# Double-buffered table tile, regrouped PSUM and reordered engine steps in the node stage, weight-load waits, and a new split of the final scaling

A Trainium2 kernel in raw Bass, reviewed for correctness before it was run.

## The reference

~~~python
import numpy as np
import jax
import jax.numpy as jnp
def _softmax(x, axis=-1):
    return jax.nn.softmax(x, axis=axis)
def _gelu(x):
    return jax.nn.gelu(x, approximate=True)
def _silu(x):
    return jax.nn.silu(x)
def _sigmoid(x):
    return jax.nn.sigmoid(x)
def _layernorm(x, axis=-1, eps=1e-05):
    m = jnp.mean(x, axis=axis, keepdims=True)
    v = jnp.var(x, axis=axis, keepdims=True)
    return (x - m) / jnp.sqrt(v + eps)
def _scatter_add(tgt, idx, src, axis=0):
    return tgt.at[idx].add(src)
def _segment_sum(src, seg, n):
    return jax.ops.segment_sum(src, seg, n)
kernel_name = 'mk_gnn_ffn_d1_gnn_r8_6fe119'
def setup_inputs(seed: int=0):
    np.random.seed(seed)
    _w = jnp.asarray
    def _rec_inputs():
        import jax
        import jax.numpy as jnp
        _gk = jax.random.key(seed)
        x = -0.0002117 + 1 * jax.random.normal(jax.random.fold_in(_gk, 1), (6250, 256), jnp.float32)
        src = jax.random.randint(jax.random.fold_in(_gk, 2), (200000,), 0, 6250, jnp.int32)
        dst = jax.random.randint(jax.random.fold_in(_gk, 3), (200000,), 0, 6250, jnp.int32)
        _o = jnp.argsort(dst, stable=True)
        src = src[_o]
        dst = dst[_o]
        edge_attr_2 = jax.random.uniform(jax.random.fold_in(_gk, 11), (200000, 2), jnp.float32, 0.0, 1)
        return (x, src, dst, edge_attr_2)
    x, src, dst, edge_attr_2 = _rec_inputs()
    def _L0_gnn_setup():
        import jax, jax.numpy as jnp
        import numpy as np
        N_NODES = 12500
        N_EDGES = 200000
        IN_FEATS = 256
        OUT_FEATS = 64
        NUM_HEADS = 4
        key = jax.random.key(seed)
        k_h, k_adj, k_dir, k_wf, k_wr, k_af = jax.random.split(key, 6)
        h = jax.random.normal(k_h, (N_NODES, IN_FEATS), dtype=jnp.float32)
        adj = jax.random.randint(k_adj, (2, N_EDGES), 0, N_NODES, dtype=jnp.int64)
        bit = jax.random.randint(k_dir, (N_EDGES,), 0, 2).astype(jnp.float32)
        direction = jnp.stack([bit, 1.0 - bit], axis=1)
        s_w = float(np.sqrt(6.0 / (IN_FEATS + OUT_FEATS)))
        s_a = float(np.sqrt(6.0 / (NUM_HEADS + OUT_FEATS)))
        W_forward = jax.random.uniform(k_wf, (OUT_FEATS, IN_FEATS), jnp.float32, -s_w, s_w)
        W_reverse = jax.random.uniform(k_wr, (OUT_FEATS, IN_FEATS), jnp.float32, -s_w, s_w)
        attn_forward = jax.random.uniform(k_af, (1, NUM_HEADS, OUT_FEATS), jnp.float32, -s_a, s_a)
        return {'h': h, 'adj': adj, 'direction': direction, 'W_forward': W_forward, 'W_reverse': W_reverse, 'attn_forward': attn_forward}
    _L0_gnn_all = _L0_gnn_setup()
    _L0_gnn_in = {k: v for k, v in _L0_gnn_all.items() if k in ('W_forward', 'W_reverse', 'attn_forward')}
    del _L0_gnn_all
    def _L0_ffn_setup():
        import jax, jax.numpy as jnp
        import numpy as np
        B, S, H, F, E, K = (8, 512, 256, 512, 16, 2)
        EPS = 1e-05
        key = jax.random.key(seed)
        ks = jax.random.split(key, 9)
        sc = 0.02
        return {'x': jax.random.normal(ks[0], (B, S, H), dtype=jnp.float32), 'gate_w': jax.random.normal(ks[1], (H, E), dtype=jnp.float32) * sc, 'gate_b': jnp.zeros((E,), dtype=jnp.float32), 'w1': jax.random.normal(ks[2], (E, H, F), dtype=jnp.float32) * sc, 'b1': jnp.zeros((E, F), dtype=jnp.float32), 'w2': jax.random.normal(ks[3], (E, F, H), dtype=jnp.float32) * sc, 'b2': jnp.zeros((E, H), dtype=jnp.float32), 'gamma': jnp.ones((H,), dtype=jnp.float32), 'beta': jnp.zeros((H,), dtype=jnp.float32)}
    _L0_ffn_all = _L0_ffn_setup()
    _L0_ffn_in = {k: v for k, v in _L0_ffn_all.items() if k in ('gate_w', 'gate_b', 'w1', 'b1', 'w2', 'b2', 'gamma', 'beta')}
    del _L0_ffn_all
    return {'x': x, 'src': src, 'dst': dst, 'edge_attr_2': edge_attr_2, 'L0_gnn_W_forward': _L0_gnn_in['W_forward'], 'L0_gnn_W_reverse': _L0_gnn_in['W_reverse'], 'L0_gnn_attn_forward': _L0_gnn_in['attn_forward'], 'L0_ffn_gate_w': _L0_ffn_in['gate_w'], 'L0_ffn_gate_b': _L0_ffn_in['gate_b'], 'L0_ffn_w1': _L0_ffn_in['w1'], 'L0_ffn_b1': _L0_ffn_in['b1'], 'L0_ffn_w2': _L0_ffn_in['w2'], 'L0_ffn_b2': _L0_ffn_in['b2'], 'L0_ffn_gamma': _L0_ffn_in['gamma'], 'L0_ffn_beta': _L0_ffn_in['beta']}
def reference(x, src, dst, edge_attr_2, L0_gnn_W_forward, L0_gnn_W_reverse, L0_gnn_attn_forward, L0_ffn_gate_w, L0_ffn_gate_b, L0_ffn_w1, L0_ffn_b1, L0_ffn_w2, L0_ffn_b2, L0_ffn_gamma, L0_ffn_beta):
    import jax
    import jax.numpy as jnp
    def _L0_gnn_ref(h, adj, direction, W_forward, W_reverse, attn_forward):
        import jax, jax.numpy as jnp
        import numpy as np
        N_NODES = 12500
        N_EDGES = 200000
        IN_FEATS = 256
        OUT_FEATS = 64
        NUM_HEADS = 4
        N = h.shape[0]
        H = attn_forward.shape[1]
        h_fwd = h @ W_forward.T
        h_rev = h @ W_reverse.T
        src, dst = (adj[0], adj[1])
        messages = h_fwd[src] * direction[:, 0:1] + h_rev[src] * direction[:, 1:2]
        scores = jnp.einsum('ef,hf->eh', messages, attn_forward[0])
        scores = jax.nn.leaky_relu(scores, negative_slope=0.2)
        exp_scores = jnp.exp(scores - scores.max(axis=0, keepdims=True))
        sum_exp = jax.ops.segment_sum(exp_scores, dst, num_segments=N)
        norm = exp_scores / (sum_exp[dst] + 1e-10)
        outs = [jax.ops.segment_sum(messages * norm[:, hd:hd + 1], dst, num_segments=N) for hd in range(H)]
        out = jnp.stack(outs, axis=1)
        return out.reshape(N, -1)
    def _L0_ffn_ref(x, gate_w, gate_b, w1, b1, w2, b2, gamma, beta):
        import jax, jax.numpy as jnp
        import numpy as np
        B, S, H, F, E, K = (8, 512, 256, 512, 16, 2)
        EPS = 1e-05
        gate_logits = x @ gate_w + gate_b
        topk_vals, topk_idx = jax.lax.top_k(gate_logits, K)
        topk_w = jax.nn.softmax(topk_vals, axis=-1)
        h = jax.nn.relu(jnp.einsum('bsh,ehf->bsef', x, w1) + b1)
        expert_out = jnp.einsum('bsef,efh->bseh', h, w2) + b2
        sel = jnp.take_along_axis(expert_out, topk_idx[:, :, :, None], axis=2)
        moe = jnp.sum(topk_w[..., None] * sel, axis=2)
        y = x + moe
        mu = jnp.mean(y, axis=-1, keepdims=True)
        var = jnp.var(y, axis=-1, keepdims=True)
        return (y - mu) / jnp.sqrt(var + EPS) * gamma + beta
    edge_index = jnp.stack([src, dst])
    x = x + _L0_gnn_ref(_layernorm(x, axis=-1), edge_index, edge_attr_2, L0_gnn_W_forward, L0_gnn_W_reverse, L0_gnn_attn_forward)
    x = x + _L0_ffn_ref(_layernorm(x, axis=-1)[None], L0_ffn_gate_w, L0_ffn_gate_b, L0_ffn_w1, L0_ffn_b1, L0_ffn_w2, L0_ffn_b2, L0_ffn_gamma, L0_ffn_beta)[0]
    return x
_drawn_inputs = setup_inputs
def setup_inputs(seed=0):
    import zlib
    import numpy as np
    out = dict(_drawn_inputs(seed))
    spreads = {'L0_ffn_gate_b': (0.0, 0.1),
     'L0_ffn_b1': (0.0, 0.759),
     'L0_ffn_b2': (0.0, 0.1),
     'L0_ffn_gamma': (1.0, 0.2),
     'L0_ffn_beta': (0.0, 0.1)}
    factors = {}
    for name, (base, spread) in spreads.items():
        noise = np.random.default_rng([zlib.crc32(name.encode()), seed]).standard_normal(out[name].shape)
        drawn = base * np.exp(spread * noise) if base else spread * noise
        out[name] = jnp.asarray(drawn.astype(out[name].dtype))
    for name, factor in factors.items():
        out[name] = (out[name] * factor).astype(out[name].dtype)
    return out
~~~

## The kernel before

This version passed the check below.

Parts that the change does not touch are left out, as marked.

~~~python
from contextlib import ExitStack
import concourse.bass as bass
from concourse import mybir
F32 = mybir.dt.float32
BF16 = mybir.dt.bfloat16
I32 = mybir.dt.int32
U32 = mybir.dt.uint32
ALU = mybir.AluOpType
ACT = mybir.ActivationFunctionType
AX = mybir.AxisListType
ds = bass.ds
P = 128
N = 6250
D = 256
HD = 64
HEADS = 4
NT = -(-N // P)
NP = NT * P
LAST = N - (NT - 1) * P
U = 7
NG = NT // U
assert NG * U == NT and NG % 2 == 1
EDGES = 200000
K = 8
CHUNK = K * P
RING = 4
EARLY = 2
NCH = -(-EDGES // (CHUNK * RING)) * RING
NIT = NCH // RING
W = 64
WSH = 6
EXTRA = 8192
MAXWIN = NP // W
COLS = HD + HEADS
ROW = 2 * COLS
NCB = NCH // 2
assert NCB <= P
E = 16
F = 512
KC = D // P
FC = F // P
R5 = 4
LEAST = -(-2 * N // P // R5)
assert LEAST >= 3
NJ = (2 * N + E * (P - 1)) // P + 1
NJ += -NJ % R5
CAP = -(-(N + P) // P) * P
SLOTS = E * CAP + P
XROW = D + 2
G2 = 2 * NT
STEPS = 5
CONSTANTS = 13
FAR = 1.0e6
LN_EPS = 1e-5
HEADROOM = 40.0
def after(eng, sem, count):
    if isinstance(count, int) and count <= 0:
        return
    eng.wait_ge(sem, count)
def settle(eng, turns):
    eng.sem_inc(turns, 1)
def reuse(u, depth, unroll):
    d = 1
    while ((u - d) % unroll) % depth != u % depth:
        d += 1
    return d
def groups(eng, step, last_apart=True):
    step(0)
    with eng.Fori(1, NG - 1) as i:
        step(i)
    step(NG - 1)
def alternate(eng, step):
    step(0, 0, 0)
    step(1, 1, 0)
# ... lines 75 to 78 left out
def build(nc, x, src, dst, attr, w_fwd, w_rev, w_fwd_t, w_rev_t, attn_t, gate_w, gate_b,
          w1, b1, w2, b2, gamma, beta, out):
    table = nc.dram_tensor("node_table", (NP, ROW), F32).ap()
    dispatched = nc.dram_tensor("dispatched", (SLOTS, XROW), F32).ap()
    expert_rows = nc.dram_tensor("expert_rows", (2 * NP, D), F32).ap()
    residual = nc.dram_tensor("residual", (NP, D), F32).ap()
    with ExitStack() as whole:
        def tensors(ctx):
            def sb(name, shape, dt=F32):
                return ctx.enter_context(nc.sbuf_tensor(name, shape, dt))
            def ps(name, shape, dt=F32):
                return ctx.enter_context(nc.psum_tensor(name, shape, dt))
            def sem(name):
                return ctx.enter_context(nc.semaphore(name))
# ... lines 93 to 109 left out
            acc = gsb("acc", [P, 2, NP + W])
            acc_e = gsb("acc_e", [HEADS, NP + W])
            run_max = gsb("run_max", [P, K, HEADS])
            neg_shift = gsb("neg_shift", [P, 1])
            stage_edges(nc, tensors, locals())
            stage_nodes(nc, tensors, locals())
        with ExitStack() as moe:
            msb, _, _ = tensors(moe)
            stage_experts(nc, tensors, locals())
def stage_edges(nc, tensors, g):
    x, src, dst, attr, table, dispatched = (g[n] for n in ("x", "src", "dst", "attr", "table", "dispatched"))
    ident, ones, eps, iota_w, token_rows, acc, acc_e, run_max, neg_shift = (
        g[n] for n in ("ident", "ones", "eps", "iota_w", "token_rows", "acc", "acc_e", "run_max", "neg_shift"))
    with ExitStack() as edges:
        esb, _, esem = tensors(edges)
# ... lines 125 to 137 left out
        with ExitStack() as ctx:
# ... lines 139 to 142 left out
            w_all = sb("w_all", [P, KC, ROW])
            stats = sb("stats", [P, U, 6])
            mv = sb("mv", [P, U, 2])
            rstd = sb("rstd", [P, U])
            xn = sb("xn", [P, U, D])
            xn_t = sb("xn_t", [P, 2, KC, P])
            tab = sb("tab", [P, U, ROW])
            tab_max = sb("tab_max", [P, 2, HEADS])
            ten = sb("ten", [P, 10])
            ten_max = sb("ten_max", [10, 1])
            lohi = sb("lohi", [P, 2, NCH])
            lohi_c = sb("lohi_c", [P, 4])
            row = sb("row", [1, 4, NCH])
# ... lines 156 to 173 left out
            s_xt = sem("xn_transposed")
            s_xtc = sem("xn_t_copied")
            s_tab = sem("table_tile_done")
            s_tabc = sem("table_tile_copied")
            s_max = sem("table_max_taken")
            s_big = sem("group_max_taken")
            s_stored = sem("table_stored")
            s_ws = sem("score_weights_done")
            s_wsc = sem("score_weights_copied")
            s_lohi = sem("chunk_ranges")
            s_lohit = sem("chunk_ranges_transposed")
            s_lohic = sem("chunk_columns")
            s_rows = sem("chunk_rows")
# ... lines 187 to 195 left out
            with nc.Block() as block:
                @block.sync
                def _(sp):
                    for d, (nat, tr) in enumerate(((g["w_fwd"], g["w_fwd_t"]), (g["w_rev"], g["w_rev_t"]))):
                        sp.dma_start(w_nat[:, d, :], nat).then_inc(s_w, 16)
                        sp.dma_start(w_all[:, :, d * COLS:d * COLS + HD],
                                     tr.rearrange("(c p) f -> p c f", p=P)).then_inc(s_w, 16)
                    sp.dma_start(attn_sb[:, :], g["attn_t"]).then_inc(s_w, 16)
                    xv = x.rearrange("(g u p) d -> g p u d", p=P, u=U)
                    for i in range(NG):
# ... lines 206 to 213 left out
                def _(pool):
                    pool.memset(ident[:, :], 0.0).then_inc(s_init, 1)
                    pool.wait_ge(s_init, 1)
                    pool.affine_select(out=ident[:, :], in_=ident[:, :], compare_op=ALU.not_equal, fill=1.0,
                                       base=0, pattern=[[-1, P]], channel_multiplier=1).then_inc(s_ident, 1)
                    pool.memset(ones[:, :], 1.0).then_inc(s_ident, 1)
                    pool.iota(iota_w[:, :], pattern=[[1, W]], base=0, channel_multiplier=0,
                              allow_small_or_imprecise_dtypes=True).then_inc(s_ident, 1)
                    pool.memset(acc_e[:, :], 0.0)
                    pool.memset(acc[:, :, :], 0.0)
                    pool.wait_ge(s_stored, 16 * NG)
                    for s in range(EARLY):
                        pool.wait_ge(index_ready[s], 16)
                        gather(pool, s)
                @block.scalar
                def _(act):
                    def copy(t, u):
                        act.wait_ge(s_xt, t + 1)
                        after(act, s_tab, t - reuse(u, 2, U) + 1)
                        act.activation(xn_t[:, u % 2, :, :], p_xt[:, u % 2, 0:D].rearrange("p (c n) -> p c n", c=KC),
                                       ACT.Copy).then_inc(s_xtc, 1)
                    def table_copy(t, u, i):
                        act.wait_ge(s_tab, t + 1)
                        if u == 0 and not (isinstance(i, int) and i == 0):
                            act.wait_ge(s_stored, i * 16)
                            act.wait_ge(s_max, i)
                        act.activation(tab[:, u, :], p_tab[:, u % 2, 0:ROW], ACT.Copy).then_inc(s_tabc, 1)
                    act.wait_ge(s_eps, 1)
                    def deviation(i):
                        act.wait_ge(s_mv, i + 1)
                        act.activation(rstd[:, :], mv[:, :, 1], ACT.Sqrt, bias=eps[:, 0:1]).then_inc(s_rstd, 1)
                    tv = table.rearrange("(g u p) c -> g p u c", p=P, u=U)
                    def step(i):
                        for u in range(U):
                            copy(i * U + u, u)
                            if u:
                                table_copy(i * U + u - 1, u - 1, i)
                            if u == U - 3 and not (isinstance(i, int) and i == NG - 1):
                                act.wait_ge(s_xn, (i + 1) * U)
                                deviation(i + 1)
                        table_copy(i * U + U - 1, U - 1, i)
                        act.wait_ge(s_tabc, (i + 1) * U)
                        act.dma_start(tv[i] if isinstance(i, int) else
                                      tv[ds(i, 1)].rearrange("g p u c -> (g p) u c"), tab[:, :, :])\
                           .then_inc(s_stored, 16)
                    deviation(0)
                    groups(act, step)
                @block.tensor
                def _(pe):
                    pe.wait_ge(s_w, 5 * 16)
                    for d in range(2):
                        for c in range(KC):
                            last = pe.matmul(p_a[:, (2 * d + c) * HEADS:(2 * d + c + 1) * HEADS],
# ... lines 267 to 297 left out
                    pe.wait_ge(s_ten, 3)
                    pe.transpose(p_d[0:10, 0:P], ten[:, :], ident[:, :]).then_inc(s_tent, 1)
                    pe.wait_ge(s_lohic, 2)
                    for q in range(4):
# ... lines 302 to 304 left out
                    pe.wait_ge(s_tenc, 1)
                    pe.transpose(p_d[0:1, P:P + 10], ten_max[:, :], ident[0:10, 0:10]).then_inc(s_tenr, 1)
                    pe.wait_ge(s_first, 1)
                    pe.matmul(p_c[:, 0:NCH], ones[0:1, :], row[:, 0, :], start=True, stop=True).then_inc(s_firstb, 1)
                    pe.wait_ge(s_shift, 1)
                    pe.matmul(p_d[:, 2 * P:2 * P + 1], ones[0:1, :], small[0:1, 9:10], start=True,
                              stop=True).then_inc(s_shiftb, 1)
                @block.vector
                def _(dve):
# ... lines 314 to 324 left out
                        last = dve.tensor_copy(w_all[:, :, d * COLS + HD:(d + 1) * COLS],
                                               p_a[:, 2 * d * HEADS:2 * (d + 1) * HEADS]
                                               .rearrange("p (c h) -> p c h", c=KC))
                    last.then_inc(s_wsc, 1)
                    link(dve.memset(stats[:, :, :], 0.0))
                    base = done[0]
                    def step(i):
                        n = base + 2 * i
                        dve.wait_ge(s_x, 16 * (i + 1))
                        for u in range(U):
                            last = dve.bn_stats(stats[:, u, :], token_rows[:, ds(i * U + u, 1), 0:D]
                                                .rearrange("p a d -> p (a d)"))
                        last.then_inc(s_chain, 1)
                        dve.wait_ge(s_chain, n + 1)
                        settle(dve, turns)
                        for u in range(U):
                            last = dve.bn_aggr(mv[:, u, :], stats[:, u, :])
                        last.then_inc(s_mv, 1)
                        dve.wait_ge(s_rstd, i + 1)
                        dve.reciprocal(rstd[:, :], rstd[:, :]).then_inc(s_chain, 1)
                        dve.wait_ge(s_chain, n + 2)
                        for u in range(U):
                            after(dve, s_xt, (i - 1) * U + u + 1)
                            dve.tensor_scalar(xn[:, u, :], token_rows[:, ds(i * U + u, 1), 0:D]
                                              .rearrange("p a d -> p (a d)"),
                                              mv[:, u, 0:1], rstd[:, u:u + 1], ALU.subtract, ALU.mult)\
                               .then_inc(s_xn, 1)
                    def largest(i):
                        dve.wait_ge(s_tabc, (i + 1) * U)
                        after(dve, s_max, i)
                        scores = tab[:, :, :].rearrange("p u (d c) -> p d c u", d=2)[:, :, HD:COLS, :]
                        dve.tensor_reduce(ten[:, 0:8].rearrange("p (d h) -> p d h", d=2), scores, AX.X, ALU.max,
                                          apply_absolute_value=True).then_inc(s_big, 1)
                        dve.wait_ge(s_big, i + 1)
                        dve.tensor_tensor(tab_max[:, :, :], tab_max[:, :, :],
                                          ten[:, 0:8].rearrange("p (d h) -> p d h", d=2), ALU.max).then_inc(s_max, 1)
                    step(0)
                    with dve.Fori(1, NG) as i:
                        step(i)
                        largest(i - 1)
                    largest(NG - 1)
                    done[0] = base + 2 * NG
                    dve.wait_ge(s_edge, 32)
                    link(dve.tensor_copy(dst_rel[:, :], dst_i[:, :]))
                    by_chunk = dst_rel[:, :].rearrange("p (c k) -> p c k", k=K)
                    dve.tensor_reduce(lohi[:, 0, :], by_chunk, AX.X, ALU.min).then_inc(s_lohi, 1)
                    dve.tensor_reduce(lohi[:, 1, :], by_chunk, AX.X, ALU.max).then_inc(s_lohi, 1)
                    dve.wait_ge(s_max, NG)
                    dve.tensor_copy(ten[:, 0:8], tab_max[:, :, :].rearrange("p d h -> p (d h)")).then_inc(s_ten, 1)
                    for d in range(2):
                        dve.tensor_reduce(ten[:, 8 + d:9 + d], attr_all[:, d, :], AX.X, ALU.max,
                                          apply_absolute_value=True).then_inc(s_ten, 1)
                    dve.wait_ge(s_lohit, 1)
                    parts = p_a[0:NCB, :].rearrange("p (m b q) -> p m b q", m=2, b=2)
# ... lines 379 to 410 left out
        with ExitStack() as ctx:
# ... lines 412 to 433 left out
            x_summed = sem("extra_window_summed")
            def chunks(eng, begin, step, begun=0):
                loaded = begin(0)
                for s in range(begun, RING):
                    step(s, s, 0, loaded)
                with eng.Fori(1, NIT) as it:
                    loaded = begin(it)
                    for s in range(RING):
                        step(it * RING + s, s, it, loaded)
            def load(eng, ap, most):
                return nc.values_load_multi_w_load_instructions(
                    ap, engines=[eng.engine], min_val=0, max_val=most)[1]
# ... lines 446 to 454 left out
            with nc.Block() as block:
                @block.sync
                def _(sp):
                    def step(c, s, it, _):
                        after(sp, gathered[s], 16 * K * it)
                        sp.dma_start(index[:, s, :], src[c] if isinstance(c, int)
                                     else src[ds(c, 1)].rearrange("a p k -> (a p) k")).then_inc(index_ready[s], 16)
                    chunks(sp, lambda it: None, step, RING)
                @block.gpsimd
# ... lines 464 to 564 left out
def stage_nodes(nc, tensors, g):
# ... lines 566 to 570 left out
    G = 2 * U
    with ExitStack() as ctx:
# ... lines 573 to 614 left out
        cmp = sb("cmp", [P, NJ, E])
        start = sb("start", [P, NJ])
        turn_f = sb("turn_f", [P, NJ // R5])
        turns_f = sb("turns_f", [P, 1])
        row_f = sb("row_f", [P, NJ])
        gap = sb("gap", [P, NT])
        p_g = ps("p_g", [P, 2, 512])
        p_t = ps("p_t", [P, 2, 512])
        p_l = ps("p_l", [P, 512])
        p_e = ps("p_e", [P, 512])
        p_s = ps("p_s", [P, 512])
        p_n = ps("p_n", [P, 2, 256])
        s_in = sem("router_loaded")
        s_hm = sem("head_max_ready")
        s_hmt = sem("head_max_transposed")
        s_top = sem("score_max_ready")
        s_eps = sem("eps_scaled")
        s_diag = sem("eps_diagonal")
        s_epsb = sem("eps_broadcast")
# ... lines 634 to 665 left out
        pool_turns = sem("pool_turns3")
        def final(i):
            return isinstance(i, int) and i == NG - 1
        def first(i):
            return isinstance(i, int) and i == 0
        with nc.Block() as block:
            @block.sync
            def _(sp):
# ... lines 674 to 676 left out
                def step(i, v, k):
                    sp.wait_ge(s_x1, (i + 1) * U)
                    sp.dma_start(rv[i] if isinstance(i, int) else
                                 rv[ds(i, 1)].rearrange("g p u d -> (g p) u d"), x1[:, v, :, :])\
                      .then_inc(s_out[v], 16)
                    sp.wait_ge(s_nm, (i + 1) * U)
                    sp.dma_start(token_rows[:, ds(i * U, U), :], xn[:, v, :, 0:D]).then_inc(s_kept[v], 16)
                alternate(sp, step)
                for v in range(2):
                    sp.wait_ge(s_out[v], 16 * ((NG + 1 - v) // 2))
                sp.wait_ge(s_run, 1)
                sp.wait_ge(s_c, CONSTANTS)
                for e in range(0, E, 4):
                    rows = nc.values_load_multi_w_load_instructions(
                        run_end[:, e:e + 4], engines=[sp.engine], min_val=0, max_val=SLOTS - P)[1]
                    for row in rows:
                        sp.dma_start(dispatched[ds(row, P), :], pad_row[:, :]).then_inc(s_pad, 16)
                sp.dma_start(dispatched[E * CAP:SLOTS, :], pad_row[:, :]).then_inc(s_pad, 16)
                for v in range(2):
                    sp.wait_ge(s_kept[v], 16 * ((NG + 1 - v) // 2))
                sp.wait_ge(s_pad, 16 * (E + 1))
            @block.gpsimd
            def _(pool):
# ... lines 700 to 706 left out
                for tile, n, by, rows in ((iota_e, E, 1, 0), (iota_m, NT, P, 0), (iota_j, NJ, 1, 0),
                                          (region, E, CAP, 0), (token, U, P, 1)):
                    pool.iota(tile[:, :], pattern=[[by, n]], base=0, channel_multiplier=rows,
                              allow_small_or_imprecise_dtypes=True).then_inc(s_c, 1)
                pool.iota(total[:, :, 0], pattern=[[CAP, E]], base=0, channel_multiplier=0,
                          allow_small_or_imprecise_dtypes=True).then_inc(s_c, 1)
                pool.wait_ge(s_c2, 4)
                pool.affine_select(out=earlier[:, :], in_=earlier[:, :], compare_op=ALU.is_gt, fill=0.0,
# ... lines 715 to 722 left out
                def dispatch(i, v):
                    pool.wait_ge(s_nm, (i + 1) * U)
                    pool.wait_ge(s_ready, i + 1)
                    settle(pool, pool_turns)
# ... lines 727 to 734 left out
            def _(act):
                act.wait_ge(s_top, 1)
                act.activation(eps4[:, :], top4[:, :], ACT.Exp, bias=neg_shift[0:HEADS, 0:1]).then_inc(s_eps, 1)
                def stage(i):
                    for u in range(U):
                        t = i * U + u
                        after(act, s_gt, t - U + 1)
                        act.activation(staged[:, u, :, :], acc[:, :, ds(t * P, P)], ACT.Copy).then_inc(s_st, 1)
                def totals(i):
                    act.wait_ge(s_pre, i + 1)
                    after(act, s_slot, STEPS * i)
                    act.activation(total[:, :, 1:1 + G], p_n[:, 1, 0:E * G].rearrange("p (e g) -> p e g", g=G),
                                   ACT.Copy).then_inc(s_tot, 1)
                def step(i, v, k):
                    if not first(i):
                        totals(i - 1)
                    if not final(i):
                        stage(i + 1)
                    act.wait_ge(s_rc, 2 * i + 2)
                    after(act, s_kept[v], 16 * k)
                    after(act, sent[v], 16 * G * k)
                    for u in range(U):
                        act.activation(xn[:, v, u, 0:D], x1[:, v, u, :], ACT.Identity,
                                       bias=nmr[:, u:u + 1], scale=rstd[:, u:u + 1]).then_inc(s_nm, 1)
                    for u in range(U):
                        t = i * U + u
# ... lines 761 to 767 left out
                def deviation(i):
                    act.wait_ge(s_mv, i + 1)
                    act.activation(rstd[:, :], mv[:, :, 1], ACT.Sqrt, bias=eps[:, 0:1]).then_inc(s_sd, 1)
                stage(0)
                deviation(0)
# ... lines 773 to 777 left out
            def _(pe):
                pe.wait_ge(s_hm, 1)
                pe.transpose(p_s[0:HEADS, 0:P], head_max[:, :], ident[:, :]).then_inc(s_hmt, 1)
                for t in range(NT):
                    last = pe.transpose(p_e[:, t * HEADS:(t + 1) * HEADS], acc_e[:, t * P:(t + 1) * P],
                                        ident[0:HEADS, 0:HEADS])
                last.then_inc(s_et, 1)
                pe.wait_ge(s_diag, 1)
                pe.matmul(p_s[:, P:P + HEADS], ones[0:HEADS, :], diag4[:, :], start=True, stop=True)\
                  .then_inc(s_epsb, 1)
                pe.wait_ge(s_in, 32)
                pe.wait_ge(s_c, CONSTANTS)
                def sums(i):
                    for u in range(U):
                        t = i * U + u
                        pe.wait_ge(s_st, t + 1)
                        after(pe, s_attn, t - reuse(u, 2, U) + 1)
                        for b in range(2):
                            last = pe.transpose(p_g[:, u % 2, b * P:(b + 1) * P], staged[:, u, b, :], ident[:, :])
                        last.then_inc(s_gt, 1)
                def counts(i):
                    pe.wait_ge(s_take, i + 1)
                    after(pe, s_tot, i)
                    after(pe, s_slot, STEPS * i)
                    flat = takes[:, :, :].rearrange("p e g -> p (e g)")
                    pe.matmul(p_n[:, 0, 0:E * G], earlier[:, :], flat, start=True, stop=True)
                    pe.matmul(p_n[:, 1, 0:E * G], ones_b[:, :], flat, start=True, stop=True).then_inc(s_pre, 1)
                def product(i, u):
                    t = i * U + u
                    pe.wait_ge(s_xc, t + 1)
                    for c in range(KC):
                        last = pe.matmul(p_l[:, u * E:(u + 1) * E], xt[:, u % 2, c, :], gate_w[:, c, :],
                                         start=(c == 0), stop=(c == KC - 1))
                    last.then_inc(s_l, 1)
                def step(i, v, k):
                    if not first(i):
                        counts(i - 1)
                    if not final(i):
                        sums(i + 1)
                    after(pe, s_lg, i)
                    for u in range(U):
                        t = i * U + u
                        pe.wait_ge(s_nm, t + 1)
                        after(pe, s_xc, t - reuse(u, 2, U) + 1)
                        for c in range(KC):
# ... lines 823 to 832 left out
            def _(dve):
                dve.tensor_reduce(head_max[:, :], run_max[:, :, :].rearrange("p k h -> p h k"), AX.X, ALU.max)\
                   .then_inc(s_hm, 1)
                dve.wait_ge(s_hmt, 1)
                dve.tensor_reduce(top4[:, :], p_s[0:HEADS, 0:P], AX.X, ALU.max).then_inc(s_top, 1)
                dve.wait_ge(s_eps, 1)
                dve.tensor_scalar(diag4[:, :], ident[0:HEADS, 0:HEADS], eps4[:, 0:1], 1e-10, ALU.mult, ALU.mult)\
# ... lines 840 to 848 left out
                link(dve.tensor_tensor(inv[:, :, :], p_e[:, 0:NT * HEADS].rearrange("p (t h) -> p t h", h=HEADS),
                                       eps_b[:, :].unsqueeze(1).broadcast_to([P, NT, HEADS]), ALU.add))
                link(dve.reciprocal(inv[:, :, :], inv[:, :, :]))
                dve.wait_ge(s_in, 32)
                dve.wait_ge(s_c, CONSTANTS)
                def attention(i, v, k):
                    for u in range(U):
                        t = i * U + u
                        dve.wait_ge(s_gt, t + 1)
                        after(dve, s_x1, t - U + 1)
                        dve.tensor_tensor(attn[:, u, :].rearrange("p (h f) -> p h f", h=HEADS),
                                          p_g[:, u % 2, 0:D].rearrange("p (h f) -> p h f", h=HEADS),
                                          inv[:, ds(t, 1), :].rearrange("p a h -> p (a h)").unsqueeze(2)
                                          .broadcast_to([P, HEADS, HD]), ALU.mult).then_inc(s_attn, 1)
                    after(dve, s_nm, (i - 1) * U)
                    after(dve, s_out[v], 16 * k)
                    for u in range(U):
                        t = i * U + u
                        dve.wait_ge(s_attn, t + 1)
                        dve.tensor_tensor(x1[:, v, u, :], attn[:, u, :], tile_row(token_rows, t), ALU.add)\
                           .then_inc(s_x1, 1)
# ... lines 870 to 923 left out
                def statistics(i, v):
                    for u in range(U):
                        dve.wait_ge(s_x1, i * U + u + 1)
                        last = dve.bn_stats(stats[:, u, :], x1[:, v, u, :])
                    last.then_inc(s_bn, 1)
                    dve.wait_ge(s_bn, i + 1)
                    after(dve, s_nm, i * U)
                    settle(dve, turns)
                    for u in range(U):
                        last = dve.bn_aggr(mv[:, u, :], stats[:, u, :])
                    last.then_inc(s_mv, 1)
                def inverse(i):
                    dve.wait_ge(s_sd, i + 1)
                    dve.reciprocal(rstd[:, :], rstd[:, :]).then_inc(s_rc, 1)
                    dve.wait_ge(s_rc, 2 * i + 1)
                    dve.scalar_tensor_tensor(out=nmr[:, :], in0=mv[:, :, 0], scalar=-1.0, in1=rstd[:, :],
                                             op0=ALU.mult, op1=ALU.mult).then_inc(s_rc, 1)
                def step(i, v, k):
                    if not first(i):
# ... lines 943 to 985 left out
def stage_experts(nc, tensors, g):
# ... lines 987 to 990 left out
    with ExitStack() as ctx:
        sb, ps, sem = tensors(ctx)
        w1_sb = sb("w1_sb", [P, E, KC, F])
        w2_sb = sb("w2_sb", [P, E, FC, D])
        b1_sb = sb("b1_sb", [P, E * FC])
        second = sb("second", [P, R5])
        back = sb("back", [P, R5, 1], I32)
        xs = sb("xs", [P, R5, XROW])
        xt = sb("xt5", [P, 2, KC, P])
        hid = sb("hid", [P, 2, F])
        hid_t = sb("hid_t", [P, 2, FC, P])
        b2_t = sb("b2_t", [P, R5, D])
        ys = sb("ys", [P, R5, D])
        p_x = ps("p_x5", [P, 2, 512])
        p_h = ps("p_h", [P, 2, 512])
        p_ht = ps("p_ht", [P, 2, 512])
        p_y = ps("p_y", [P, 2, 512])
        turns = sem("pool_turns5")
        s_b1 = sem("hidden_biases")
        s_w = sem("expert_weights")
        s_second = sem("second_known")
        s_xs = [sem(f"xs_loaded{u}") for u in range(R5)]
        s_b2 = [sem(f"b2_loaded{u}") for u in range(R5)]
        s_t = sem("xs_transposed")
# ... lines 1015 to 1022 left out
        s_gone = [sem(f"result_scattered{u}") for u in range(R5)]
        def turns_of(eng, step):
            more, = nc.values_load_multi_w_load_instructions(more_turns[:, :], engines=[eng.engine],
                                                             min_val=LEAST - 2, max_val=NJ // R5 - 2)[1]
# ... lines 1027 to 1035 left out
        def behind(r, last, ahead):
            return last and r + ahead >= R5
        def load(eng, of, i, first, n, most=E - 1):
            return nc.values_load_multi_w_load_instructions(
                of[:, ds(i * R5 + first, n)], engines=[eng.engine], min_val=0, max_val=most)[1]
        with nc.Block() as block:
# ... lines 1042 to 1053 left out
                    pool.wait_ge(s_gone[r], n * 16)
            @block.sync
            def _(sp):
                sp.dma_start(b1_sb[:, :], g["b1"]).then_inc(s_b1, 16)
                for e in range(E):
                    sp.dma_start(w1_sb[:, e, :, :], g["w1"][e].rearrange("(c p) f -> p c f", p=P)).then_inc(s_w, 16)
                    sp.dma_start(w2_sb[:, e, :, :], g["w2"][e].rearrange("(c p) d -> p c d", p=P)).then_inc(s_w, 16)
                    sp.wait_ge(s_w, 32 * (e + 1))
            @block.scalar
            def _(act):
                def rows_t(j, u):
                    act.wait_ge(s_t, j + 1)
                    after(act, s_h, j - 1)
                    act.activation(xt[:, u, :, :], p_x[:, u, 0:D].rearrange("p (c n) -> p c n", c=KC), ACT.Copy)\
# ... lines 1068 to 1075 left out
                def fetch(j, r, e, row):
                    after(act, s_t, j - R5 + 1)
                    after(act, s_bi, j - R5 + 1)
                    act.dma_start(xs[:, r, :], dispatched[ds(row, P), :]).then_inc(s_xs[r], 16)
                    after(act, s_ys, j - R5 + 1)
                    act.dma_start(b2_t[:, r, :], g["b2"][ds(e, 1), :].rearrange("a d -> (a d)")
                                  .partition_broadcast(P)).then_inc(s_b2[r], 16)
                AHEAD = R5 - 1
# ... lines 1084 to 1099 left out
                for v in range(2):
                    act.wait_ge(sent[v], 16 * 2 * U * ((NG + 1 - v) // 2))
                e0 = load(act, expert_of_tile, 0, 0, AHEAD)
                row0 = load(act, row_of_tile, 0, 0, AHEAD, E * CAP)
# ... lines 1104 to 1110 left out
            def _(pe):
# ... lines 1112 to 1118 left out
                def first_layer(j, u, e):
                    pe.wait_ge(s_w, e * 32 + 32)
                    pe.wait_ge(s_tc, j + 1)
                    after(pe, s_hc, j - 1)
# ... lines 1123 to 1175 left out
    with ExitStack() as ctx:
# ... lines 1177 to 1179 left out
        y1 = sb("y1", [P, 2, U, D])
        beta = sb("beta", [P, D])
        res = sb("res", [P, 2, U, D])
        mix = sb("mix", [P, 2, U, D])
        norm = sb("norm", [P, 2, U, D])
        done = sb("done", [P, 2, U, D])
        stats = sb("stats6", [P, U, 6])
        mv = sb("mv6", [P, U, 2])
        rstd = sb("rstd6", [P, U])
        nmr = sb("nmr6", [P, U])
        s_g = sem("gamma_beta_loaded")
        s_rb = sem("beta_added")
        s_y = [sem(f"expert_rows_loaded{v}") for v in range(2)]
        s_res = [sem(f"residual_loaded{v}") for v in range(2)]
        s_m0 = sem("first_choice_added")
        s_m1 = sem("second_choice_added")
        s_bn = sem("stats_ready6")
        s_mv = sem("mean_var_ready6")
        s_sd = sem("deviation_ready6")
        s_rc = sem("rstd_ready6")
        s_nm = sem("normalised6")
        s_gm = sem("gamma_applied")
        s_pgm = sem("gamma_applied_pool")
        s_f = sem("final_ready")
        s_out = [sem(f"final_stored{v}") for v in range(2)]
        turns = sem("dve_turns6")
        ON_DVE = 4
        last_k = NG // 2
        with nc.Block() as block:
            def tiles(i):
                return [(0, U, P)] if not final(i) else [(0, U - 1, P), (U - 1, 1, LAST)]
            def final(i):
                return isinstance(i, int) and i == NG - 1
            def dram(rows, i, u, n, real):
# ... lines 1214 to 1247 left out
            def _(act):
                def step(i, v, k):
                    act.wait_ge(s_mv, i + 1)
                    act.activation(rstd[:, :], mv[:, :, 1], ACT.Sqrt, bias=eps[:, 0:1]).then_inc(s_sd, 1)
                    act.wait_ge(s_rc, 2 * i + 2)
                    after(act, s_f, (i - 1) * U)
                    for u in range(U):
                        act.activation(norm[:, v, u, :], mix[:, v, u, :], ACT.Identity, bias=nmr[:, u:u + 1],
                                       scale=rstd[:, u:u + 1]).then_inc(s_nm, 1)
                alternate(act, step)
            @block.gpsimd
            def _(pool):
                pool.wait_ge(s_g, 32)
                on_pool = U - ON_DVE
                def step(i, v, k):
                    pool.wait_ge(s_res[v], 16 * (k + 1) if not final(i) else 16 * (k + 2))
                    for u in range(U):
                        pool.tensor_tensor(res[:, v, u, :], res[:, v, u, :], beta[:, :], ALU.add).then_inc(s_rb, 1)
                    for u in range(ON_DVE, U):
                        pool.wait_ge(s_nm, i * U + u + 1)
                        pool.tensor_tensor(norm[:, v, u, :], norm[:, v, u, :], gamma[:, :], ALU.mult)\
                            .then_inc(s_pgm, 1)
                    after(pool, s_out[v], 16 * k)
                    for u in range(U):
                        pool.wait_ge(s_rb, i * U + u + 1)
                        if u < ON_DVE:
                            pool.wait_ge(s_gm, i * ON_DVE + u + 1)
                        else:
                            pool.wait_ge(s_pgm, i * on_pool + u - ON_DVE + 1)
                        pool.tensor_tensor(done[:, v, u, :], norm[:, v, u, :], res[:, v, u, :], ALU.add)\
                            .then_inc(s_f, 1)
                alternate(pool, step)
            @block.vector
            def _(dve):
# ... lines 1282 to 1285 left out
                def scale(i, v):
                    for u in range(ON_DVE):
                        dve.wait_ge(s_nm, i * U + u + 1)
                        dve.tensor_tensor(norm[:, v, u, :], norm[:, v, u, :], gamma[:, :], ALU.mult).then_inc(s_gm, 1)
                def step(i, v, k):
                    dve.wait_ge(s_y[v], 32 * (k + 1) if not final(i) else 32 * (k + 2))
                    after(dve, s_nm, (i - 1) * U)
                    for u in range(U):
# ... lines 1294 to 1302 left out
                    for u in range(U):
                        dve.wait_ge(s_m1, i * U + u + 1)
                        last = dve.bn_stats(stats[:, u, :], mix[:, v, u, :])
                    last.then_inc(s_bn, 1)
                    dve.wait_ge(s_bn, i + 1)
                    after(dve, s_nm, i * U)
# ... lines 1309 to 1325 left out
def kernel(**inputs):
# ... lines 1327 to 1355 left out
    for name, value in arrays.items():
        value = np.ascontiguousarray(value)
        feeds[f"in_{name}"] = value
        given[name] = nc.dram_tensor(f"in_{name}", value.shape, mybir.dt.from_np(value.dtype),
                                     kind="ExternalInput").ap()
    out = nc.dram_tensor("out", (N, D), F32, kind="ExternalOutput").ap()
# ... lines 1362 to 1365 left out
~~~

## The change

The change aims to cut stalls in a GNN and mixture-of-experts kernel. The node table is staged through two halves of `tab` with one store semaphore each, so copying the next group overlaps the store and maximum of the previous one. In the node stage `p_s` and `p_e` share banks with `p_l` and `p_n`. That lets `p_g` hold a whole group, and staging and transposes run ahead of the routing counts. Expert weight loads now wait one by one, one more tile of the gamma product moves to the Vector engine, and unused names are removed.

~~~diff
--- before.py
+++ after.py
@@ -46,9 +46,8 @@
 NJ += -NJ % R5
 CAP = -(-(N + P) // P) * P
 SLOTS = E * CAP + P
 XROW = D + 2
-G2 = 2 * NT
 STEPS = 5
 CONSTANTS = 13
 FAR = 1.0e6
 LN_EPS = 1e-5
@@ -63,9 +62,9 @@
     d = 1
     while ((u - d) % unroll) % depth != u % depth:
         d += 1
     return d
-def groups(eng, step, last_apart=True):
+def groups(eng, step):
     step(0)
     with eng.Fori(1, NG - 1) as i:
         step(i)
     step(NG - 1)
@@ -112,11 +111,9 @@
             run_max = gsb("run_max", [P, K, HEADS])
             neg_shift = gsb("neg_shift", [P, 1])
             stage_edges(nc, tensors, locals())
             stage_nodes(nc, tensors, locals())
-        with ExitStack() as moe:
-            msb, _, _ = tensors(moe)
-            stage_experts(nc, tensors, locals())
+        stage_experts(nc, tensors, locals())
 def stage_edges(nc, tensors, g):
     x, src, dst, attr, table, dispatched = (g[n] for n in ("x", "src", "dst", "attr", "table", "dispatched"))
     ident, ones, eps, iota_w, token_rows, acc, acc_e, run_max, neg_shift = (
         g[n] for n in ("ident", "ones", "eps", "iota_w", "token_rows", "acc", "acc_e", "run_max", "neg_shift"))
@@ -145,9 +142,9 @@
             mv = sb("mv", [P, U, 2])
             rstd = sb("rstd", [P, U])
             xn = sb("xn", [P, U, D])
             xn_t = sb("xn_t", [P, 2, KC, P])
-            tab = sb("tab", [P, U, ROW])
+            tab = sb("tab", [P, 2, U, ROW])
             tab_max = sb("tab_max", [P, 2, HEADS])
             ten = sb("ten", [P, 10])
             ten_max = sb("ten_max", [10, 1])
             lohi = sb("lohi", [P, 2, NCH])
@@ -176,9 +173,9 @@
             s_tab = sem("table_tile_done")
             s_tabc = sem("table_tile_copied")
             s_max = sem("table_max_taken")
             s_big = sem("group_max_taken")
-            s_stored = sem("table_stored")
+            s_stored = [sem("table_stored0"), sem("table_stored1")]
             s_ws = sem("score_weights_done")
             s_wsc = sem("score_weights_copied")
             s_lohi = sem("chunk_ranges")
             s_lohit = sem("chunk_ranges_transposed")
@@ -220,9 +217,10 @@
                     pool.iota(iota_w[:, :], pattern=[[1, W]], base=0, channel_multiplier=0,
                               allow_small_or_imprecise_dtypes=True).then_inc(s_ident, 1)
                     pool.memset(acc_e[:, :], 0.0)
                     pool.memset(acc[:, :, :], 0.0)
-                    pool.wait_ge(s_stored, 16 * NG)
+                    for v in range(2):
+                        pool.wait_ge(s_stored[v], 16 * ((NG + 1 - v) // 2))
                     for s in range(EARLY):
                         pool.wait_ge(index_ready[s], 16)
                         gather(pool, s)
                 @block.scalar
@@ -231,34 +229,34 @@
                         act.wait_ge(s_xt, t + 1)
                         after(act, s_tab, t - reuse(u, 2, U) + 1)
                         act.activation(xn_t[:, u % 2, :, :], p_xt[:, u % 2, 0:D].rearrange("p (c n) -> p c n", c=KC),
                                        ACT.Copy).then_inc(s_xtc, 1)
-                    def table_copy(t, u, i):
+                    def table_copy(t, u, i, v, k):
                         act.wait_ge(s_tab, t + 1)
-                        if u == 0 and not (isinstance(i, int) and i == 0):
-                            act.wait_ge(s_stored, i * 16)
-                            act.wait_ge(s_max, i)
-                        act.activation(tab[:, u, :], p_tab[:, u % 2, 0:ROW], ACT.Copy).then_inc(s_tabc, 1)
+                        if u == 0:
+                            after(act, s_stored[v], k * 16)
+                            after(act, s_max, i - 1)
+                        act.activation(tab[:, v, u, :], p_tab[:, u % 2, 0:ROW], ACT.Copy).then_inc(s_tabc, 1)
                     act.wait_ge(s_eps, 1)
                     def deviation(i):
                         act.wait_ge(s_mv, i + 1)
                         act.activation(rstd[:, :], mv[:, :, 1], ACT.Sqrt, bias=eps[:, 0:1]).then_inc(s_rstd, 1)
                     tv = table.rearrange("(g u p) c -> g p u c", p=P, u=U)
-                    def step(i):
+                    def step(i, v, k):
                         for u in range(U):
                             copy(i * U + u, u)
                             if u:
-                                table_copy(i * U + u - 1, u - 1, i)
+                                table_copy(i * U + u - 1, u - 1, i, v, k)
                             if u == U - 3 and not (isinstance(i, int) and i == NG - 1):
                                 act.wait_ge(s_xn, (i + 1) * U)
                                 deviation(i + 1)
-                        table_copy(i * U + U - 1, U - 1, i)
+                        table_copy(i * U + U - 1, U - 1, i, v, k)
                         act.wait_ge(s_tabc, (i + 1) * U)
                         act.dma_start(tv[i] if isinstance(i, int) else
-                                      tv[ds(i, 1)].rearrange("g p u c -> (g p) u c"), tab[:, :, :])\
-                           .then_inc(s_stored, 16)
+                                      tv[ds(i, 1)].rearrange("g p u c -> (g p) u c"), tab[:, v, :, :])\
+                           .then_inc(s_stored[v], 16)
                     deviation(0)
-                    groups(act, step)
+                    alternate(act, step)
                 @block.tensor
                 def _(pe):
                     pe.wait_ge(s_w, 5 * 16)
                     for d in range(2):
@@ -327,9 +325,9 @@
                                                .rearrange("p (c h) -> p c h", c=KC))
                     last.then_inc(s_wsc, 1)
                     link(dve.memset(stats[:, :, :], 0.0))
                     base = done[0]
-                    def step(i):
+                    def step(i, v, k):
                         n = base + 2 * i
                         dve.wait_ge(s_x, 16 * (i + 1))
                         for u in range(U):
                             last = dve.bn_stats(stats[:, u, :], token_rows[:, ds(i * U + u, 1), 0:D]
@@ -348,22 +346,21 @@
                             dve.tensor_scalar(xn[:, u, :], token_rows[:, ds(i * U + u, 1), 0:D]
                                               .rearrange("p a d -> p (a d)"),
                                               mv[:, u, 0:1], rstd[:, u:u + 1], ALU.subtract, ALU.mult)\
                                .then_inc(s_xn, 1)
-                    def largest(i):
+                        if not (isinstance(i, int) and i == 0):
+                            largest(i - 1, 1 - v)
+                    def largest(i, v):
                         dve.wait_ge(s_tabc, (i + 1) * U)
                         after(dve, s_max, i)
-                        scores = tab[:, :, :].rearrange("p u (d c) -> p d c u", d=2)[:, :, HD:COLS, :]
+                        scores = tab[:, v, :, :].rearrange("p u (d c) -> p d c u", d=2)[:, :, HD:COLS, :]
                         dve.tensor_reduce(ten[:, 0:8].rearrange("p (d h) -> p d h", d=2), scores, AX.X, ALU.max,
                                           apply_absolute_value=True).then_inc(s_big, 1)
                         dve.wait_ge(s_big, i + 1)
                         dve.tensor_tensor(tab_max[:, :, :], tab_max[:, :, :],
                                           ten[:, 0:8].rearrange("p (d h) -> p d h", d=2), ALU.max).then_inc(s_max, 1)
-                    step(0)
-                    with dve.Fori(1, NG) as i:
-                        step(i)
-                        largest(i - 1)
-                    largest(NG - 1)
+                    alternate(dve, step)
+                    largest(NG - 1, 0)
                     done[0] = base + 2 * NG
                     dve.wait_ge(s_edge, 32)
                     link(dve.tensor_copy(dst_rel[:, :], dst_i[:, :]))
                     by_chunk = dst_rel[:, :].rearrange("p (c k) -> p c k", k=K)
@@ -617,14 +614,13 @@
         turn_f = sb("turn_f", [P, NJ // R5])
         turns_f = sb("turns_f", [P, 1])
         row_f = sb("row_f", [P, NJ])
         gap = sb("gap", [P, NT])
-        p_g = ps("p_g", [P, 2, 512])
+        p_g = ps("p_g", [P, U + 1, D])
         p_t = ps("p_t", [P, 2, 512])
         p_l = ps("p_l", [P, 512])
-        p_e = ps("p_e", [P, 512])
-        p_s = ps("p_s", [P, 512])
         p_n = ps("p_n", [P, 2, 256])
+        p_s, p_e = p_l, p_n[:, 0, :]
         s_in = sem("router_loaded")
         s_hm = sem("head_max_ready")
         s_hmt = sem("head_max_transposed")
         s_top = sem("score_max_ready")
@@ -745,12 +741,12 @@
                     after(act, s_slot, STEPS * i)
                     act.activation(total[:, :, 1:1 + G], p_n[:, 1, 0:E * G].rearrange("p (e g) -> p e g", g=G),
                                    ACT.Copy).then_inc(s_tot, 1)
                 def step(i, v, k):
+                    if not final(i):
+                        stage(i + 1)
                     if not first(i):
                         totals(i - 1)
-                    if not final(i):
-                        stage(i + 1)
                     act.wait_ge(s_rc, 2 * i + 2)
                     after(act, s_kept[v], 16 * k)
                     after(act, sent[v], 16 * G * k)
                     for u in range(U):
@@ -787,14 +783,14 @@
                   .then_inc(s_epsb, 1)
                 pe.wait_ge(s_in, 32)
                 pe.wait_ge(s_c, CONSTANTS)
                 def sums(i):
+                    after(pe, s_attn, i * U)
                     for u in range(U):
                         t = i * U + u
                         pe.wait_ge(s_st, t + 1)
-                        after(pe, s_attn, t - reuse(u, 2, U) + 1)
                         for b in range(2):
-                            last = pe.transpose(p_g[:, u % 2, b * P:(b + 1) * P], staged[:, u, b, :], ident[:, :])
+                            last = pe.transpose(p_g[:, u, b * P:(b + 1) * P], staged[:, u, b, :], ident[:, :])
                         last.then_inc(s_gt, 1)
                 def counts(i):
                     pe.wait_ge(s_take, i + 1)
                     after(pe, s_tot, i)
@@ -809,12 +805,12 @@
                         last = pe.matmul(p_l[:, u * E:(u + 1) * E], xt[:, u % 2, c, :], gate_w[:, c, :],
                                          start=(c == 0), stop=(c == KC - 1))
                     last.then_inc(s_l, 1)
                 def step(i, v, k):
+                    if not final(i):
+                        sums(i + 1)
                     if not first(i):
                         counts(i - 1)
-                    if not final(i):
-                        sums(i + 1)
                     after(pe, s_lg, i)
                     for u in range(U):
                         t = i * U + u
                         pe.wait_ge(s_nm, t + 1)
@@ -851,14 +847,14 @@
                 link(dve.reciprocal(inv[:, :, :], inv[:, :, :]))
                 dve.wait_ge(s_in, 32)
                 dve.wait_ge(s_c, CONSTANTS)
                 def attention(i, v, k):
+                    dve.wait_ge(s_gt, (i + 1) * U)
                     for u in range(U):
                         t = i * U + u
-                        dve.wait_ge(s_gt, t + 1)
                         after(dve, s_x1, t - U + 1)
                         dve.tensor_tensor(attn[:, u, :].rearrange("p (h f) -> p h f", h=HEADS),
-                                          p_g[:, u % 2, 0:D].rearrange("p (h f) -> p h f", h=HEADS),
+                                          p_g[:, u, :].rearrange("p (h f) -> p h f", h=HEADS),
                                           inv[:, ds(t, 1), :].rearrange("p a h -> p (a h)").unsqueeze(2)
                                           .broadcast_to([P, HEADS, HD]), ALU.mult).then_inc(s_attn, 1)
                     after(dve, s_nm, (i - 1) * U)
                     after(dve, s_out[v], 16 * k)
@@ -995,18 +991,18 @@
         b1_sb = sb("b1_sb", [P, E * FC])
         second = sb("second", [P, R5])
         back = sb("back", [P, R5, 1], I32)
         xs = sb("xs", [P, R5, XROW])
-        xt = sb("xt5", [P, 2, KC, P])
+        xt = sb("xt4", [P, 2, KC, P])
         hid = sb("hid", [P, 2, F])
         hid_t = sb("hid_t", [P, 2, FC, P])
         b2_t = sb("b2_t", [P, R5, D])
         ys = sb("ys", [P, R5, D])
-        p_x = ps("p_x5", [P, 2, 512])
+        p_x = ps("p_x4", [P, 2, 512])
         p_h = ps("p_h", [P, 2, 512])
         p_ht = ps("p_ht", [P, 2, 512])
         p_y = ps("p_y", [P, 2, 512])
-        turns = sem("pool_turns5")
+        turns = sem("pool_turns4")
         s_b1 = sem("hidden_biases")
         s_w = sem("expert_weights")
         s_second = sem("second_known")
         s_xs = [sem(f"xs_loaded{u}") for u in range(R5)]
@@ -1056,10 +1052,11 @@
             def _(sp):
                 sp.dma_start(b1_sb[:, :], g["b1"]).then_inc(s_b1, 16)
                 for e in range(E):
                     sp.dma_start(w1_sb[:, e, :, :], g["w1"][e].rearrange("(c p) f -> p c f", p=P)).then_inc(s_w, 16)
+                    sp.wait_ge(s_w, 32 * e + 16)
                     sp.dma_start(w2_sb[:, e, :, :], g["w2"][e].rearrange("(c p) d -> p c d", p=P)).then_inc(s_w, 16)
-                    sp.wait_ge(s_w, 32 * (e + 1))
+                    sp.wait_ge(s_w, 32 * e + 32)
             @block.scalar
             def _(act):
                 def rows_t(j, u):
                     act.wait_ge(s_t, j + 1)
@@ -1182,29 +1179,29 @@
         res = sb("res", [P, 2, U, D])
         mix = sb("mix", [P, 2, U, D])
         norm = sb("norm", [P, 2, U, D])
         done = sb("done", [P, 2, U, D])
-        stats = sb("stats6", [P, U, 6])
-        mv = sb("mv6", [P, U, 2])
-        rstd = sb("rstd6", [P, U])
-        nmr = sb("nmr6", [P, U])
+        stats = sb("stats5", [P, U, 6])
+        mv = sb("mv5", [P, U, 2])
+        rstd = sb("rstd5", [P, U])
+        nmr = sb("nmr5", [P, U])
         s_g = sem("gamma_beta_loaded")
         s_rb = sem("beta_added")
         s_y = [sem(f"expert_rows_loaded{v}") for v in range(2)]
         s_res = [sem(f"residual_loaded{v}") for v in range(2)]
         s_m0 = sem("first_choice_added")
         s_m1 = sem("second_choice_added")
-        s_bn = sem("stats_ready6")
-        s_mv = sem("mean_var_ready6")
-        s_sd = sem("deviation_ready6")
-        s_rc = sem("rstd_ready6")
-        s_nm = sem("normalised6")
+        s_bn = sem("stats_ready5")
+        s_mv = sem("mean_var_ready5")
+        s_sd = sem("deviation_ready5")
+        s_rc = sem("rstd_ready5")
+        s_nm = sem("normalised5")
         s_gm = sem("gamma_applied")
         s_pgm = sem("gamma_applied_pool")
         s_f = sem("final_ready")
         s_out = [sem(f"final_stored{v}") for v in range(2)]
-        turns = sem("dve_turns6")
-        ON_DVE = 4
+        turns = sem("dve_turns5")
+        ON_DVE = 5
         last_k = NG // 2
         with nc.Block() as block:
             def tiles(i):
                 return [(0, U, P)] if not final(i) else [(0, U - 1, P), (U - 1, 1, LAST)]
~~~

## The check

The check is the build for the chip, then a run in the instruction-level simulator with its race detector on. The run must end, and the outputs must be finite and agree with the reference within bounds. The ways it can end:

A. it passes
B. a data race: two accesses to the same memory (SBUF, PSUM or DRAM) that nothing orders, a PSUM bank conflict among them
C. a semaphore race: a wait that different increments can meet, or an increment or clear that is not ordered with a wait and can change what the wait sees
D. deadlock or hang: instructions wait on each other for ever, whether the build finds the cycle, the simulator stops, or the run times out
E. NaN or inf turns up in an output or on the way
F. wrong values: finite, but they differ from the reference by more than the check allows
G. a read of memory that was never written or still holds another tile's data, or an access out of bounds
H. the build refuses the kernel: no space, an operand or instruction that the hardware rules do not allow, or a check of the builder such as low-precision accumulation
I. the chip stops the program with an error

## The review, before the run

Sizes: NT = 49, U = 7, NG = 7. `alternate` pairs even groups with v=0 and odd groups with v=1. The last group is i=6, v=0, k=3, assuming its omitted tail follows its other uses.

**`tab`, two halves.**
- ScalarE writes `tab[:, v, u, :]`. The store DMA and VectorE's `largest` read it.
- Reuse by group i needs store i-2, ordered by `after(act, s_stored[v], k * 16)`. For i=2, k=1 the wait is for 16, which is store 0.
- Reuse also needs `largest(i-2)`, which leaves `s_max` at i-1. That is exactly `after(act, s_max, i - 1)`, and `s_max` follows the reduce through `s_big`.
- A second store on one semaphore is issued only after the first was awaited.
- GpSimd waits for 16*((NG+1-v)//2), which is 64 and 48. Four even and three odd stores give those values.
- `largest(i - 1, 1 - v)` reads the other half, and the tail call `largest(NG - 1, 0)` matches i=6.
- VectorE's order is the same as before: step(i), then largest(i-1). `s_chain` still advances by two per group.
- The cost is 3808 more bytes per partition. The visible tensors, with estimates for the omitted ones, come to about 200 KB, under the usable limit.

**PSUM in the node stage.**
- `p_g` [P, 8, 256] takes four banks, `p_t` two, `p_l` one and `p_n` one, eight in all. No 128-column transpose crosses a bank.
- Two tiles of `p_g` now share a bank, so per-tile waits would let a PE write meet a VectorE read. The new waits cover whole groups: `after(pe, s_attn, i * U)` before `sums(i)` and `dve.wait_ge(s_gt, (i + 1) * U)` before `attention(i)`.
- `p_s` aliases `p_l`. The first `product` waits on `s_xc`, which descends from `s_nm`, `s_rc`, `x1` and `inv`. `inv` needs `eps_b`, the last read of `p_s`.
- `p_e` aliases `p_n[:, 0, :]` and uses 196 of 256 columns. It is read for `inv` under `link`, long before `counts(0)`, which needs `s_take`.
- Each `start=True` group in a shared bank closes before another opens, so the written bits are safe.

**Reordered steps (least trusted).** PE now runs `sums(i+1)` before `counts(i-1)`, and ScalarE runs `stage(i+1)` before `totals(i-1)`. A cycle needs VectorE to wait for counts(i-1) before attention(i) or statistics(i). VectorE's `step` body is omitted, but the passing version constrains it.
- With two `p_g` slots, old `sums(i)` at u=6 waited for `s_attn` 7i+5. Attention(i) therefore had to precede the products of group i-1, and so the choice that raises `s_take` for counts(i-1).
- ScalarE must run `deviation(i)` in step i-1, before `totals(i-1)` in step i. VectorE's slot work on `s_tot` therefore already follows statistics(i).
- New `sums(i+1)` needs only attention(i) and stage(i+1). Stage(i+1) needs only sums(i) and the end of ScalarE's step i-1. No cycle forms.
- `counts(i-1)` still precedes the products of group i on PE, so `takes` stays protected. `total` and `p_n` keep their `s_slot` and `s_tot` waits.

**Expert weights.** After w1 the sync queue waits for 32e+16, after w2 for 32e+32. PE's wait for `e * 32 + 32` still means both have landed.

**Final scaling.** With `ON_DVE = 5`, VectorE raises `s_gm` five times per group and GpSimd raises `s_pgm` twice. The waits `i * ON_DVE + u + 1` and `i * on_pool + u - ON_DVE + 1` follow the constant. Tile 6, the partial one, stays on GpSimd. `norm` reuse is held by `s_f`.

**Clean-up.** `G2`, `last_apart` and `msb` are unused in the visible code. An omitted use would stop the build, as would a renamed tensor that collided. Neither looks likely. Arithmetic and dtypes are unchanged.

Chances: A 88%, B 4%, C 1%, D 3%, E 0.5%, F 1%, G 0.5%, H 2%, I 0%.

Forecast: A

## The result

The version passed the check.

## Which parts matter

Each of these was run through the same check:

- the change without its part at lines 1008 to 1206 (from `turns = sem("pool_turns5")`) of the kernel before: passed the check

## Why

The run passed, so the orders below held in the simulator. The one other run kept everything except the part at lines 1008 to 1206, and it also passed. That part holds the weight-load waits, `ON_DVE` and some renames. The `tab`, PSUM and reordering parts therefore stand without it. No run splits those three from each other.

**Two halves of `tab`.** Group i overwrites the half that group i-2 used.
- The store is closed by `after(act, s_stored[v], k * 16)`. For i=2, k=1 asks for 16, the count of store 0.
- Stores i-2 and i-1 can be in flight together, because step i-1 waits only for store i-3. With one shared semaphore, a wait for 16*(i-1) could be met by a mixture of increments from both stores (not run). One semaphore per half removes that.
- The maximum is closed by `after(act, s_max, i - 1)`, the count that `largest(i-2)` leaves. A second chain backs it: the copies that precede the first `table_copy` need `xn` of group i, which VectorE writes after `largest(i-2)`.
- `largest(i - 1, 1 - v)` selects the other half. Passing `v` would read the half being filled (not run).
- GpSimd's final waits are 64 and 48, for four even stores and three odd ones.

**`p_g`.** Eight slots of 256 fp32 columns fill four banks, so two tiles share a bank. `after(pe, s_attn, i * U)` opens `sums(i)` only after all of attention(i-1). `dve.wait_ge(s_gt, (i + 1) * U)` opens attention only after all of `sums(i)`. The old per-tile `dve.wait_ge(s_gt, t + 1)` would have let VectorE read tile 0 while PE wrote tile 1 in the same bank (not run). Asking for `(i + 1) * U` in `sums(i)` would have made each side wait for the other (not run).

**Aliases.** The banks add up to 4+2+1+1 = 8. Separate `p_s` and `p_e` would make ten.
- `p_s` and `p_e` lie in different banks, `p_l` and `p_n`. VectorE's first read of `p_s` waits for `s_hmt` alone, while PE may still be transposing into `p_e`. Both would fit in one bank by size (132 + 196 columns), but that read and that write could then meet (not run).
- The first `product` depends on `s_xc`, hence on `x1` and `inv`, so it follows the uses of `p_s`.
- `counts(0)` stands in PE's step 1, after products of group 0, which depend on `inv` and so on the read of `p_e`.

**Reordering.** On PE, `sums(i+1)` now stands before `counts(i-1)` and waits for attention(i). In the old code `sums(i)` at u=6 waited for 7i+5 attention tiles and stood before the products of group i-1. Attention(i) therefore already preceded the choice that raises `s_take` for `counts(i-1)`, and no cycle closes. On ScalarE, the one wait in `stage(i+1)` is for `sums(i)`, which PE issued one step earlier.

**Weights and `ON_DVE`.** The total per expert is still 32, and PE waits for `e * 32 + 32`. `s_gm` rises by five per group and `s_pgm` by two, and the waits are computed from `ON_DVE` and `on_pool`. A literal 4 in one of them would have left a count wrong (not run).

The evidence does not settle the omitted lines, such as the body of `link`, the read into `eps_b` and the rest of VectorE's `step`. The old weight waits passed too, in the kernel before and in the other run, so the check did not need the new one. Nothing shows whether anything became faster.

## On a chip

The Trainium skill, "PSUM — Partial Sum Buffer", says that two engines on one bank and quadrant at once raise an error even at disjoint columns, so on a chip `p_g`, `p_l` and `p_n` rest on the semaphore chains traced above and on waits in the omitted lines. No chip run or timing is shown, so the intended saving in stalls is open.

## The review in hindsight

The forecast was right. The deciding step was the treatment of the reordered engines. With VectorE's `step` hidden, the review took the old two-slot wait, "old `sums(i)` at u=6 waited for `s_attn` 7i+5", and derived where attention(i) must stand. That closed the deadlock suspicion from visible lines. The counts for `tab` were also worked out with numbers.

One comparison was left implicit. Each alias was checked against its host bank, `p_s` against `p_l` and `p_e` against `p_n`, but `p_s` was not compared with `p_e` in words. VectorE's first read of `p_s` waits only for `s_hmt`, so PE's transposes into `p_e` can overlap it. The line `p_s, p_e = p_l, p_n[:, 0, :]` keeps them in different banks, and that should have been stated.

## What to carry to other kernels

When PSUM tiles are packed two to a bank, replace per-tile waits by waits that cover everything sharing the bank, because disjoint columns do not prevent a collision. When scratch tensors are aliased onto other banks, check each against its host and the aliases against one another. When a buffer is doubled so that two stores can be in flight, give each half its own semaphore and check the wait against the trip two groups earlier. When steps of an engine are reordered, find which waits now stand earlier and show that none depends on the work moved behind it.
